# Separate buffer for the RMS-normalised rows, with projection, gram, gelu and residual steps reordered on the PE, ACT and DVE queues

A Trainium2 kernel in raw Bass, reviewed for correctness before it was run.

## The reference

~~~python
import numpy as np
import jax
import jax.numpy as jnp
def _softmax(x, axis=-1):
    return jax.nn.softmax(x, axis=axis)
def _gelu(x):
    return jax.nn.gelu(x, approximate=True)
def _silu(x):
    return jax.nn.silu(x)
def _sigmoid(x):
    return jax.nn.sigmoid(x)
def _layernorm(x, axis=-1, eps=1e-05):
    m = jnp.mean(x, axis=axis, keepdims=True)
    v = jnp.var(x, axis=axis, keepdims=True)
    return (x - m) / jnp.sqrt(v + eps)
def _scatter_add(tgt, idx, src, axis=0):
    return tgt.at[idx].add(src)
def _segment_sum(src, seg, n):
    return jax.ops.segment_sum(src, seg, n)
kernel_name = 'mk_seq_preln_d1_jaxref_r4_49629d'
def setup_inputs(seed: int=0):
    np.random.seed(seed)
    _w = jnp.asarray
    def _L0_attn_setup():
        import jax, jax.numpy as jnp
        import numpy as np
        B, S, D, H, DFF = (4, 512, 256, 16, 1024)
        HD = D // H
        def rmsnorm(x, scale, eps=1e-06):
            var = jnp.mean(jnp.square(x), axis=-1, keepdims=True)
            return x * jax.lax.rsqrt(var + eps) * scale
        def gdn_attention(x, wq, bq, wk, bk, wv, bv, wbeta, bbeta, wo, bo):
            b, s, _ = x.shape
            q = (x @ wq + bq).reshape(b, s, H, HD)
            k = (x @ wk + bk).reshape(b, s, H, HD)
            v = (x @ wv + bv).reshape(b, s, H, HD)
            k = k / (jnp.linalg.norm(k, axis=-1, keepdims=True) + 1e-06)
            beta = jax.nn.sigmoid(x @ wbeta + bbeta)[..., None]
            q = jnp.transpose(q, (1, 0, 2, 3))
            k = jnp.transpose(k, (1, 0, 2, 3))
            v = jnp.transpose(v, (1, 0, 2, 3))
            beta = jnp.transpose(beta, (1, 0, 2, 3))
            def _step(Sm, inputs):
                q_t, k_t, v_t, beta_t = inputs
                Sk = jnp.einsum('bhde,bhe->bhd', Sm, k_t)
                delta = v_t - Sk
                Sm = Sm + beta_t[..., None] * jnp.einsum('bhd,bhe->bhde', delta, k_t)
                o_t = jnp.einsum('bhde,bhe->bhd', Sm, q_t)
                return (Sm, o_t)
            S0 = jnp.zeros((b, H, HD, HD), x.dtype)
            _, outputs = jax.lax.scan(_step, S0, (q, k, v, beta))
            outputs = jnp.transpose(outputs, (1, 0, 2, 3)).reshape(b, s, D)
            return outputs @ wo + bo
        key = jax.random.key(seed)
        ks = jax.random.split(key, 16)
        s = 1.0 / np.sqrt(D)
        inp = {'x': jax.random.normal(ks[0], (B, S, D), jnp.float32), 'wq': jax.random.normal(ks[1], (D, D), jnp.float32) * s, 'bq': jnp.zeros((D,), jnp.float32), 'wk': jax.random.normal(ks[2], (D, D), jnp.float32) * s, 'bk': jnp.zeros((D,), jnp.float32), 'wv': jax.random.normal(ks[3], (D, D), jnp.float32) * s, 'bv': jnp.zeros((D,), jnp.float32), 'wbeta': jax.random.normal(ks[4], (D, H), jnp.float32) * s, 'bbeta': jnp.zeros((H,), jnp.float32), 'wo': jax.random.normal(ks[5], (D, D), jnp.float32) * s, 'bo': jnp.zeros((D,), jnp.float32), 'w1': jax.random.normal(ks[6], (D, DFF), jnp.float32) * s, 'b1': jnp.zeros((DFF,), jnp.float32), 'w2': jax.random.normal(ks[7], (DFF, D), jnp.float32) * (1.0 / np.sqrt(DFF)), 'b2': jnp.zeros((D,), jnp.float32), 'ln1_scale': jnp.ones((D,), jnp.float32), 'ln2_scale': jnp.ones((D,), jnp.float32)}
        return inp
    _L0_attn_in = _L0_attn_setup()
    def _L0_ffn_setup():
        import jax, jax.numpy as jnp
        import numpy as np
        R = 64
        key = jax.random.key(seed)
        k1, k2, k3 = jax.random.split(key, 3)
        B, S, D_IN, D_OUT = (8, 1024, 256, 256)
        x = jax.random.normal(k1, (B, S, D_IN), dtype=jnp.float32)
        weight = jax.random.normal(k2, (D_OUT, D_IN), dtype=jnp.float32) * (1.0 / np.sqrt(D_IN))
        disha = jax.random.normal(k3, (R, D_OUT), dtype=jnp.float32) * 0.01
        return {'x': x, 'weight': weight, 'disha': disha}
    _L0_ffn_in = _L0_ffn_setup()
    _d = {'L0_attn_x': _L0_attn_in['x'], 'L0_attn_wq': _L0_attn_in['wq'], 'L0_attn_bq': _L0_attn_in['bq'], 'L0_attn_wk': _L0_attn_in['wk'], 'L0_attn_bk': _L0_attn_in['bk'], 'L0_attn_wv': _L0_attn_in['wv'], 'L0_attn_bv': _L0_attn_in['bv'], 'L0_attn_wbeta': _L0_attn_in['wbeta'], 'L0_attn_bbeta': _L0_attn_in['bbeta'], 'L0_attn_wo': _L0_attn_in['wo'], 'L0_attn_bo': _L0_attn_in['bo'], 'L0_attn_w1': _L0_attn_in['w1'], 'L0_attn_b1': _L0_attn_in['b1'], 'L0_attn_w2': _L0_attn_in['w2'], 'L0_attn_b2': _L0_attn_in['b2'], 'L0_attn_ln1_scale': _L0_attn_in['ln1_scale'], 'L0_attn_ln2_scale': _L0_attn_in['ln2_scale'], 'L0_ffn_weight': _L0_ffn_in['weight'], 'L0_ffn_disha': _L0_ffn_in['disha']}
    _x0 = _d['L0_attn_x']
    _d['L0_attn_x'] = jax.random.normal(jax.random.fold_in(jax.random.key(seed), 1), (16, 512, 256), dtype=_x0.dtype)
    del _x0
    return _d
def reference(L0_attn_x, L0_attn_wq, L0_attn_bq, L0_attn_wk, L0_attn_bk, L0_attn_wv, L0_attn_bv, L0_attn_wbeta, L0_attn_bbeta, L0_attn_wo, L0_attn_bo, L0_attn_w1, L0_attn_b1, L0_attn_w2, L0_attn_b2, L0_attn_ln1_scale, L0_attn_ln2_scale, L0_ffn_weight, L0_ffn_disha):
    def _L0_attn_ref(x, wq, bq, wk, bk, wv, bv, wbeta, bbeta, wo, bo, w1, b1, w2, b2, ln1_scale, ln2_scale):
        import jax, jax.numpy as jnp
        import numpy as np
        B, S, D, H, DFF = (4, 512, 256, 16, 1024)
        HD = D // H
        def rmsnorm(x, scale, eps=1e-06):
            var = jnp.mean(jnp.square(x), axis=-1, keepdims=True)
            return x * jax.lax.rsqrt(var + eps) * scale
        def gdn_attention(x, wq, bq, wk, bk, wv, bv, wbeta, bbeta, wo, bo):
            b, s, _ = x.shape
            q = (x @ wq + bq).reshape(b, s, H, HD)
            k = (x @ wk + bk).reshape(b, s, H, HD)
            v = (x @ wv + bv).reshape(b, s, H, HD)
            k = k / (jnp.linalg.norm(k, axis=-1, keepdims=True) + 1e-06)
            beta = jax.nn.sigmoid(x @ wbeta + bbeta)[..., None]
            q = jnp.transpose(q, (1, 0, 2, 3))
            k = jnp.transpose(k, (1, 0, 2, 3))
            v = jnp.transpose(v, (1, 0, 2, 3))
            beta = jnp.transpose(beta, (1, 0, 2, 3))
            def _step(Sm, inputs):
                q_t, k_t, v_t, beta_t = inputs
                Sk = jnp.einsum('bhde,bhe->bhd', Sm, k_t)
                delta = v_t - Sk
                Sm = Sm + beta_t[..., None] * jnp.einsum('bhd,bhe->bhde', delta, k_t)
                o_t = jnp.einsum('bhde,bhe->bhd', Sm, q_t)
                return (Sm, o_t)
            S0 = jnp.zeros((b, H, HD, HD), x.dtype)
            _, outputs = jax.lax.scan(_step, S0, (q, k, v, beta))
            outputs = jnp.transpose(outputs, (1, 0, 2, 3)).reshape(b, s, D)
            return outputs @ wo + bo
        residual = x
        h = rmsnorm(x, ln1_scale)
        h = gdn_attention(h, wq, bq, wk, bk, wv, bv, wbeta, bbeta, wo, bo)
        x = h + residual
        residual = x
        h = rmsnorm(x, ln2_scale)
        h = jax.nn.gelu(h @ w1 + b1) @ w2 + b2
        return h + residual
    def _L0_ffn_ref(x, weight, disha):
        import jax, jax.numpy as jnp
        import numpy as np
        R = 64
        result = jnp.einsum('bsd,od->bso', x, weight)
        r = disha.shape[0]
        pooled = x.reshape(*x.shape[:-1], x.shape[-1] // r, r).sum(axis=-2)
        return result + pooled @ disha
    x = L0_attn_x
    x = x + _L0_attn_ref(_layernorm(x, axis=-1), L0_attn_wq, L0_attn_bq, L0_attn_wk, L0_attn_bk, L0_attn_wv, L0_attn_bv, L0_attn_wbeta, L0_attn_bbeta, L0_attn_wo, L0_attn_bo, L0_attn_w1, L0_attn_b1, L0_attn_w2, L0_attn_b2, L0_attn_ln1_scale, L0_attn_ln2_scale)
    x = x + _L0_ffn_ref(_layernorm(x, axis=-1), L0_ffn_weight, L0_ffn_disha)
    return x
_drawn_inputs = setup_inputs
def setup_inputs(seed=0):
    import zlib
    import numpy as np
    out = dict(_drawn_inputs(seed))
    spreads = {'L0_attn_bq': (0.0, 0.1),
     'L0_attn_bk': (0.0, 0.1),
     'L0_attn_bv': (0.0, 0.1),
     'L0_attn_bbeta': (0.0, 0.311),
     'L0_attn_bo': (0.0, 0.29),
     'L0_attn_b1': (0.0, 0.432),
     'L0_attn_b2': (0.0, 0.268),
     'L0_attn_ln1_scale': (1.0, 0.2),
     'L0_attn_ln2_scale': (1.0, 0.2)}
    factors = {}
    for name, (base, spread) in spreads.items():
        noise = np.random.default_rng([zlib.crc32(name.encode()), seed]).standard_normal(out[name].shape)
        drawn = base * np.exp(spread * noise) if base else spread * noise
        out[name] = jnp.asarray(drawn.astype(out[name].dtype))
    for name, factor in factors.items():
        out[name] = (out[name] * factor).astype(out[name].dtype)
    return out
~~~

## The kernel before

This version passed the check below.

Parts that the change does not touch are left out, as marked.

~~~python
from contextlib import ExitStack
import concourse.bass as bass
from concourse import mybir
F32 = mybir.dt.float32
F16 = mybir.dt.float16
ALU = mybir.AluOpType
ACT = mybir.ActivationFunctionType
P = 128
B, S, D, H, FF = 16, 512, 256, 16, 1024
E = D // H
C = 32
CHUNKS = S // C
G4 = 4
BG = B // G4
KT = D // P
MT = FF // P
Q4 = 4
HH = 2
UN = BG * KT * HH
LN = B * KT * HH
SEL = P // LN
Q2 = Q4 // SEL
RH = G4 // 2
HN = RH * P
EPS_LN, EPS_RMS, EPS_K = 1e-5, 1e-6, 1e-6
R64 = 64
assert LN * SEL == P and BG * C == P and Q4 * C == P
class Rota:
    def __init__(self, banks, filled, act_read, dve_read, phases, done):
        self.banks, self.sems = banks, (filled, act_read, dve_read)
        self.done = done
        self.at, self.per = {}, {}
        kinds = [list(phases.values())[-1][-1][1]] * len(banks)
        for ph, fills in phases.items():
            counts = [[0, 0, 0] for _ in banks]
            for i, (name, kind) in enumerate(fills):
                b = i % len(banks)
                self.at[name] = (ph, b, tuple(counts[b]), kinds[b], kind)
                counts[b][0] += 1
# ... lines 40 to 73 left out
def gated_delta_block(nc, A):
    x, out = A["L0_attn_x"], A["out"]
    ctx = ExitStack()
    with ctx:
        def sb(name, shape, dt=F32):
            return ctx.enter_context(nc.sbuf_tensor(name, shape, dt))
        def sem(name):
            return ctx.enter_context(nc.semaphore(name))
# ... lines 82 to 133 left out
        kj = sb("kj", [P, 2, BG * KT, C], F16)
        tblk = sb("tblk", [P, 2, UN, Q4, C], F16)
        bw = 2 * BG * KT * P
        def head_blocks(name):
            flat = sb(name, [P, HH * (bw + E)], F16)
            blocks = flat[:, 0:HH * bw].rearrange("p (h z u n) -> p h z u n", h=HH, z=2, n=P)
            diag = flat[:, :].rearrange("p (h w) -> p h w", h=HH)[:, :, 0:bw].rearrange("p h (v n) -> p h v n", n=P)
            return flat, blocks, diag
        kjb_flat, kjb, kjb_diag = head_blocks("kjb")
        ub_flat, ub, ub_diag = head_blocks("ub")
        of = sb("of", [P, 2, G4, KT, P], F16)
        xd = sb("xd", [P, 2, G4, D])
        rsd, nmr = sb("rsd", [P, 2, G4]), sb("nmr", [P, 2, G4])
        x1 = sb("x1", [P, G4, D])
        ssq, sdr, rdr = sb("ssq", [P, G4]), sb("sdr", [P, G4]), sb("rdr", [P, G4])
        hd = sb("hd", [P, 2, KT, B * C], F16)
        ge = sb("ge", [P, 2, 2, HN])
        gg = sb("gg", [P, 2, MT, HN], F16)
        mv2, sdy, rdy = sb("mv2", [P, G4, 2]), sb("sdy", [P, G4]), sb("rdy", [P, G4])
        bn6d = sb("bn6d", [P, G4, 6])
        ps = [ctx.enter_context(nc.psum_tensor(f"ps{i}", [P, 512], F32)) for i in range(8)]
        state, ubank, xbank = ps[0], ps[1], [ps[2], ps[3]]
        wa_loaded, wb_loaded = sem("wa_loaded"), sem("wb_loaded")
        setup_pool, setup_act = sem("setup_pool"), sem("setup_act")
        setup_dve, setup_pe = sem("setup_dve"), sem("setup_pe")
        x_loaded, stats_ready, sd1_ready = sem("x_loaded"), sem("stats_ready"), sem("sd1_ready")
        ms_ready, sd2_ready, hs_ready = sem("ms_ready"), sem("sd2_ready"), sem("hs_ready")
        rn_ready, knhi_ready = sem("rn_ready"), sem("knhi_ready")
        kn_split, kblk_ready, beta_ready = sem("kn_split"), sem("kblk_ready"), sem("beta_ready")
        phi_ready, p_ready = sem("phi_ready"), sem("p_ready")
# ... lines 164 to 203 left out
        def tokens(ap, c, b):
            return ap.rearrange("(r b) t d -> b t r d", b=BG)[b, bass.ds(c * C, C), :, :]
        def mm3(out_, lh, rh, first, last=True, skip=False):
            passes = ((0, 0), (0, 1), (1, 0))
            for n, (a, b) in enumerate(passes):
# ... lines 209 to 211 left out
        def turn64(out_, in_, hp):
            if hp.start == 0:
                return nc.tensor.transpose(out_[hp], in_, ident[hp, hp])
            return nc.tensor.matmul(out_[hp], in_, ident[hp, hp], start=True, stop=True)
        def sp_load_a(sp, c, first=False):
            if not first:
                sp.wait_ge(*ra.on_filled("hT1", c - 1))
# ... lines 219 to 230 left out
        def pe_turn(pe, a):
            for h in range(2):
                n = f"hT{h}"
                pe.wait_ge(hs_ready, a * G4 + (h + 1) * RH)
                pe.wait_ge(*ra.on_free(n, a))
                for r in range(RH):
# ... lines 237 to 330 left out
        def pe_u(pe, c, r):
# ... lines 332 to 342 left out
            ins.then_inc(u_filled, 1)
        def pe_s_and_o(pe, c, k, r):
            pe.wait_ge(ublk_ready, c * G4 + r + 1)
            pe.wait_ge(p_ready, c * G4 + r + 1)
# ... lines 347 to 354 left out
            for b in range(BG):
                for g in range(KT):
                    for hh in range(HH):
                        s = (b * KT + g) * 2 * C + C
                        ins = mm3(xbank[r % 2][:, s:s + C], lambda z: ub[:, hh, z, b * KT + g, :],
                                  lambda z: pt[:, z, k, g, r * BG + b, hh, :], False, True, True)
            ins.then_inc(o_filled, 1)
        def add_row(out_, which):
            nc.tensor.matmul(out_, ones_row[:, :], bias_rows[:, 0, which, :], start=True, stop=False)
            nc.tensor.matmul(out_, ones_row[:, :], bias_rows[:, 1, which, :], start=False, stop=False)
        def pe_out_proj(pe, d, h):
            n = f"x1{h}"
            pe.wait_ge(o_ready, d * G4 + (h + 1) * RH)
            pe.wait_ge(*rd.on_free(n, d))
            for r in range(RH):
                add_row(rd.bank(n)[:, r * D:(r + 1) * D], 0)
                for t in range(KT):
                    ins = mm3(rd.bank(n)[:, r * D:(r + 1) * D], lambda z: of[:, z, h * RH + r, t, :],
                              lambda z: wo[:, z, t, :], False, t == KT - 1)
            ins.then_inc(rd.filled(n), 1)
        def pe_turn_d(pe, d, tag, ready):
            for h in range(2):
                n = f"{tag}{h}"
                pe.wait_ge(ready, d * G4 + (h + 1) * RH)
                pe.wait_ge(*rd.on_free(n, d))
                for r in range(RH):
                    for t in range(KT):
                        s = (r * KT + t) * P
                        ins = nc.tensor.transpose(rd.bank(n)[:, s:s + P], x1[:, h * RH + r, t * P:(t + 1) * P],
                                                  ident[:, :])
                ins.then_inc(rd.filled(n), 1)
        def pe_w1(pe, d, h, fills):
            pe.wait_ge(*rd.on_dve(f"h1{h}", d))
            for m2 in fills:
                n = f"w1{h}{m2}"
                pe.wait_ge(*rd.on_free(n, d))
                for j in range(2):
                    m = m2 * 2 + j
                    for t in range(KT):
                        ins = mm3(rd.bank(n)[:, j * HN:(j + 1) * HN], lambda z: w1[:, z, t, m * P:(m + 1) * P],
                                  lambda z: hd[:, z, t, h * HN:(h + 1) * HN], t == 0, t == KT - 1)
                ins.then_inc(rd.filled(n), 1)
        def pe_w2(pe, d, h, r, half):
            n = f"w2{h}"
            if r == 0 and half == 0:
                pe.wait_ge(*rd.on_free(n, d))
                pe.wait_ge(gl_ready[h], d * 4 + 4)
            if half == 0:
                add_row(rd.bank(n)[:, r * D:(r + 1) * D], 1)
            for m in range(half * MT // 2, (half + 1) * MT // 2):
                ins = mm3(rd.bank(n)[:, r * D:(r + 1) * D], lambda z: gg[:, z, m, r * P:(r + 1) * P],
                          lambda z: w2[:, z, m, :], False, m == MT - 1)
            if r == RH - 1 and half == 1:
                ins.then_inc(rd.filled(n), 1)
        def pe_ffn(pe, d):
            for h in range(2):
                n = f"ff{h}"
                pe.wait_ge(*rd.on_dve(f"h2{h}", d))
                pe.wait_ge(*rd.on_free(n, d))
                for r in range(RH):
                    s = (h * RH + r) * P
                    for t in range(KT):
                        ins = mm3(rd.bank(n)[:, r * D:(r + 1) * D], lambda z: hd[:, z, t, s:s + P],
                                  lambda z: wffn[:, z, t, :], t == 0, t == KT - 1)
                ins.then_inc(rd.filled(n), 1)
        def pe_chunk(pe, c, k, t=True, a=True, d=True, o=True):
            if a:
                pe_project(pe, c + 1, "k")
                pe_project(pe, c + 1, "q")
            if o:
                pe_turn_d(pe, c - 2, "h2", hs2_ready)
            if a:
                pe_norms(pe, c + 1)
                pe_project(pe, c + 1, "v")
                pe_norms_back(pe, c + 1)
            if o:
                pe_ffn(pe, c - 2)
            if a:
                pe_beta(pe, c + 1)
            if d:
                pe_out_proj(pe, c - 1, 0)
                pe_out_proj(pe, c - 1, 1)
            if a:
                pe_gram(pe, c + 1, 0)
            if d:
                pe_turn_d(pe, c - 1, "h1", hs1_ready)
            if a:
                pe_gram(pe, c + 1, 1)
            if d:
                pe_w1(pe, c - 1, 0, [0])
            if a:
                pe_gram(pe, c + 1, 2)
            if d:
                pe_w1(pe, c - 1, 0, [1])
            if a:
                pe_gram(pe, c + 1, 3)
            if d:
                pe_w1(pe, c - 1, 0, [2])
            pe_ksqs(pe, c, k, 0)
            if d:
                pe_w1(pe, c - 1, 0, [3])
            if a:
                pe_lanes(pe, c + 1, [0, 1])
# ... lines 458 to 462 left out
            if d:
                pe_w2(pe, c - 1, 0, 0, 0)
            pe_u(pe, c, 0)
            if d:
                pe_w2(pe, c - 1, 0, 0, 1)
            pe_s_and_o(pe, c, k, 0)
            pe_u(pe, c, 1)
            if d:
                pe_w2(pe, c - 1, 0, 1, 0)
            pe_ksqs(pe, c, k, 2)
            if d:
                pe_w2(pe, c - 1, 0, 1, 1)
            pe_s_and_o(pe, c, k, 1)
            pe_u(pe, c, 2)
            if d:
                pe_w1(pe, c - 1, 1, [0, 1])
            pe_ksqs(pe, c, k, 3)
            if d:
                pe_w1(pe, c - 1, 1, [2, 3])
            pe_s_and_o(pe, c, k, 2)
            pe_u(pe, c, 3)
            if d:
                pe_w2(pe, c - 1, 1, 0, 0)
                pe_w2(pe, c - 1, 1, 0, 1)
            pe_s_and_o(pe, c, k, 3)
            if t:
                pe_turn(pe, c + 2)
            if d:
                pe_w2(pe, c - 1, 1, 1, 0)
                pe_w2(pe, c - 1, 1, 1, 1)
        def row_halves(bank):
            return bank[:, :].rearrange("p (r t n) -> p t r n", r=RH, t=KT)
        def col_halves(tile, z, h):
            return tile[:, z, :, h * HN:(h + 1) * HN].rearrange("p t (r n) -> p t r n", r=RH)
        def act_norm1(act, a):
            act.wait_ge(stats_ready, a + 1)
            nc.scalar.activation(sd1[:, :], mv[:, :, 1], ACT.Sqrt, bias=eps_ln[:, 0:1]).then_inc(sd1_ready, 1)
# ... lines 500 to 546 left out
        def act_gram(act, a, r):
            for g in range(KT):
# ... lines 549 to 552 left out
                nc.scalar.activation(dst[:, r * BG:(r + 1) * BG, g, :, :], src,
                                     ACT.Copy).then_inc(ra.act_read(n), 1)
        def act_p_high(act, a, k, r):
            act.wait_ge(*ra.on_dve(f"G{r}0", a))
            act.wait_ge(*ra.on_dve(f"G{r}1", a))
# ... lines 558 to 594 left out
        def act_o(act, c, r, d):
            act.wait_ge(o_filled, c * G4 + r + 1)
            if d:
                act.wait_ge(*rd.on_filled(f"x1{r // RH}", c - 1))
            src = xbank[r % 2][:, :].rearrange("p (b g s) -> p g b s", b=BG, g=KT)[:, :, :, C:2 * C]
            dst = of[:, 0, r, :, :].rearrange("p g (b t) -> p g b t", b=BG)
            nc.scalar.activation(dst, src, ACT.Copy).then_inc(oh_ready, 1)
        def act_layer_norm(act, d, k):
            act.wait_ge(xd_loaded, d * (16 * BG) + 16 * BG)
# ... lines 604 to 607 left out
        def act_squares(act, d):
            for r in range(G4):
                act.wait_ge(*rd.on_dve(f"x1{r // RH}", d))
                nc.scalar.activation(ge[:, r // 2, r % 2, :], x1[:, r, :], ACT.Square,
                                     accum_out=ssq[:, r:r + 1]).then_inc(ssq_ready, 1)
# ... lines 613 to 615 left out
        def act_turned_d(act, d, tag):
            for h in range(2):
                n = f"{tag}{h}"
                act.wait_ge(*rd.on_filled(n, d))
                nc.scalar.activation(col_halves(hd, 0, h), row_halves(rd.bank(n)),
                                     ACT.Copy).then_inc(rd.act_read(n), 1)
        def act_gelu(act, d, h, fills):
            for m2 in fills:
                n = f"w1{h}{m2}"
# ... lines 625 to 639 left out
        def act_chunk(act, c, k, t=True, a=True, d=True, o=True):
# ... lines 641 to 647 left out
            if o:
                act_turned_d(act, c - 2, "h2")
            if a:
                act_norms(act, c + 1)
                act_values(act, c + 1, 1 - k)
            if d:
                act_layer_norm(act, c - 1, 1 - k)
            if a:
                act_keys_high(act, c + 1, 1 - k)
                act_beta(act, c + 1)
            if d:
                act_squares(act, c - 1)
            if a:
                act_tanh(act, c + 1)
                act_gram(act, c + 1, 0)
            if d:
                act_turned_d(act, c - 1, "h1")
            if a:
                act_p_high(act, c + 1, 1 - k, 0)
                act_gram(act, c + 1, 1)
            if d:
                act_gelu(act, c - 1, 0, [0])
            if a:
                act_p_high(act, c + 1, 1 - k, 1)
                act_gram(act, c + 1, 2)
            if d:
                act_gelu(act, c - 1, 0, [1])
            if a:
                act_p_high(act, c + 1, 1 - k, 2)
                act_gram(act, c + 1, 3)
            if d:
                act_gelu(act, c - 1, 0, [2])
            if a:
                act_p_high(act, c + 1, 1 - k, 3)
            act_r(act, c, 0)
            if d:
                act_gelu(act, c - 1, 0, [3])
            if a:
                act_lanes(act, c + 1)
            act_r(act, c, 1)
            act_t(act, c)
            act_t_blocks(act, c, 0)
            act_u(act, c, 0)
            act_t_blocks(act, c, 1)
            act_o(act, c, 0, d)
            act_u(act, c, 1)
            act_t_blocks(act, c, 2)
            act_r(act, c, 2)
            act_o(act, c, 1, d)
            act_u(act, c, 2)
            if d:
                act_gelu(act, c - 1, 1, [0, 1])
            act_t_blocks(act, c, 3)
            act_r(act, c, 3)
            if d:
                act_gelu(act, c - 1, 1, [2, 3])
            if t:
                act_norm1(act, c + 2)
            act_o(act, c, 2, d)
            act_u(act, c, 3)
            if t:
                act_norm2(act, c + 2)
            act_o(act, c, 3, d)
            if t:
                act_turned(act, c + 2)
        V = nc.vector
        def dve_keep_norm(dve, n, k, d):
# ... lines 715 to 717 left out
            V.scalar_tensor_tensor(out=nmr[:, k, :], in0=mv[:, :, 0], scalar=-1.0, in1=rstd[:, :],
                                   op0=ALU.mult, op1=ALU.mult).then_inc(dve_step, own.one())
            dve.wait_ge(dve_step, own.n)
        def dve_norm1(dve, a):
# ... lines 722 to 728 left out
        def dve_norm2(dve, a):
            dve.wait_ge(sd1_ready, a + 1)
            V.reciprocal(rstd[:, :], sd1[:, :]).then_inc(dve_step, own.one())
            dve.wait_ge(dve_step, own.n)
            V.tensor_tensor(ms[:, :], mv[:, :, 1], rstd[:, :], ALU.mult).then_inc(dve_step, own.one())
            dve.wait_ge(dve_step, own.n)
            V.tensor_tensor(ms[:, :], ms[:, :], rstd[:, :], ALU.mult).then_inc(dve_step, own.one())
            dve.wait_ge(dve_step, own.n)
            V.tensor_scalar(ms[:, :], ms[:, :], EPS_RMS, None, ALU.add).then_inc(ms_ready, 1)
        def dve_norm3(dve, a):
            dve.wait_ge(sd2_ready, a + 1)
            V.reciprocal(rr[:, :], sd2[:, :]).then_inc(dve_step, own.one())
            dve.wait_ge(dve_step, own.n)
            V.tensor_tensor(rr[:, :], rr[:, :], rstd[:, :], ALU.mult).then_inc(dve_step, own.one())
            dve.wait_ge(dve_step, own.n)
            for r in range(G4):
                V.tensor_scalar(xa[:, r, :], xa[:, r, :], mv[:, r, 0:1], rr[:, r:r + 1],
                                ALU.subtract, ALU.mult).then_inc(hs_ready, 1)
        def dve_turned(dve, a):
            for h in range(2):
# ... lines 749 to 759 left out
        def dve_norms(dve, a):
            for g in range(KT):
                dve.wait_ge(*ra.on_act(f"ks{g}", a))
            V.tensor_scalar(sdk[:, :, :], sdk[:, :, :], EPS_K, None, ALU.add).then_inc(dve_step, own.one())
            dve.wait_ge(dve_step, own.n)
            V.reciprocal(rnk[:, :, :], sdk[:, :, :]).then_inc(dve_step, own.one())
# ... lines 766 to 769 left out
        def dve_beta(dve, a):
            dve.wait_ge(tanh_ready, a + 1)
            V.tensor_scalar(beta_f[:, :], beta_f[:, :], 0.5, 0.5, ALU.mult, ALU.add).then_inc(dve_step, own.one())
            dve.wait_ge(dve_step, own.n)
            V.transpose(beta_t[:, :, :].rearrange("p b t -> p (b t)"), beta_f[:, :]).then_inc(dve_step, own.one())
            dve.wait_ge(dve_step, own.n)
            V.tensor_copy(beta_j[:, :].rearrange("p (b g) -> p b g", g=KT * HH),
                          beta_t[:, :, 0:KT * HH]).then_inc(beta_ready, 1)
        def dve_keys(dve, a):
            for g in range(KT):
                n = f"kr{g}"
                dve.wait_ge(*ra.on_filled(n, a))
                V.tensor_tensor(kraw[:, g, :], kraw[:, g, :], ra.bank(n)[:, :], ALU.mult).then_inc(ra.dve_read(n), 1)
        def dve_keys_low(dve, a, k):
            dve.wait_ge(knhi_ready, a * KT + KT)
            V.tensor_tensor(kq[:, 1, k, 0, :, :], kraw[:, :, :], kq[:, 0, k, 0, :, :],
                            ALU.subtract).then_inc(kn_split, 1)
            dve.wait_ge(kn_split, a + 1)
        def dve_key_blocks(dve, a, k, r, first=False):
            if not (first and r < 2):
                dve.wait_ge(*ra.on_filled(f"G{(r - 2) % G4}1", a if r >= 2 else a - 1))
            for z in range(2):
                src = kq[:, z, k, :, :, r * P:(r + 1) * P].rearrange("p w g (b t) -> p w g b t", b=BG)
                for hh in range(HH):
                    V.tensor_scalar(kqm[:, r % 2, z, :, hh, :, :].rearrange("p (g b) w t -> p w g b t", g=KT), src,
                                    par_col[:, hh:hh + 1], None, ALU.mult)
            if not (first and r == 0):
                dve.wait_ge(*ra.on_filled(f"G{(r - 1) % G4}1", a if r else a - 1))
            src = kq[:, :, k, 0, :, r * P:(r + 1) * P].rearrange("p z g (b t) -> p z g b t", b=BG)
            for q in range(Q4):
                ins = V.tensor_scalar(kblk[:, :, :, q, :].rearrange("p z (g b) t -> p z g b t", g=KT), src,
                                      quad_col[:, q:q + 1], None, ALU.mult)
            ins.then_inc(kblk_ready, 1)
        def dve_p_mask(dve, a, r):
            dve.wait_ge(p_ready, a * G4 + r)
            for g in range(KT):
                n = f"G{r}{g}"
                dve.wait_ge(*ra.on_act(n, a))
                src = ra.bank(n)[:, :].rearrange("p (u s) -> p u s", s=2 * C)[:, :, C:2 * C]
                V.tensor_tensor(ptmp[:, g, :, :], src, causal[:, :].unsqueeze(1).to_broadcast([P, BG * HH, C]),
                                ALU.mult).then_inc(ra.dve_read(n), 1)
        def dve_p_low(dve, a, k, r):
            dve.wait_ge(phi_ready, a * G4 + r + 1)
            V.tensor_tensor(p_part(1, k, r), ptmp[:, :, :, :], p_part(0, k, r), ALU.subtract).then_inc(p_ready, 1)
        def dve_state(dve, c):
            dve.wait_ge(sh_ready, c + 1)
            V.tensor_tensor(st[:, 1, :], state[:, :], st[:, 0, :], ALU.subtract).then_inc(dve_step, own.one())
            dve.wait_ge(dve_step, own.n)
        def dve_s_blocks(dve, c, r):
            dve.wait_ge(ksqs_done, c * G4 + r)
            for z in range(2):
# ... lines 821 to 875 left out
        def dve_o(dve, c, r):
            dve.wait_ge(oh_ready, c * G4 + r + 1)
            src = xbank[r % 2][:, :].rearrange("p (b g s) -> p g b s", b=BG, g=KT)[:, :, :, C:2 * C]
            dst = of[:, :, r, :, :].rearrange("p z g (b t) -> p z g b t", b=BG)
            V.tensor_tensor(dst[:, 1], src, dst[:, 0], ALU.subtract).then_inc(o_ready, 1)
        def dve_x1(dve, d, h):
            dve.wait_ge(lnx_ready, d + 1)
            n = f"x1{h}"
            dve.wait_ge(*rd.on_filled(n, d))
            rs = slice(h * RH, (h + 1) * RH)
            V.tensor_tensor(x1[:, rs, :], rd.bank(n)[:, :].rearrange("p (r d) -> p r d", r=RH), x1[:, rs, :],
                            ALU.add).then_inc(rd.dve_read(n), 1)
        def dve_residual(dve, d, k):
            dve.wait_ge(*rd.on_dve("x10", d))
            dve.wait_ge(*rd.on_dve("x11", d))
            V.tensor_tensor(xd[:, k, :, :], xd[:, k, :, :], x1[:, :, :], ALU.add).then_inc(dve_step, own.one())
        def dve_rms(dve, d):
            dve.wait_ge(sdr_ready, d + 1)
            V.reciprocal(rdr[:, :], sdr[:, :]).then_inc(dve_step, own.one())
            dve.wait_ge(dve_step, own.n)
            for r in range(G4):
                V.tensor_scalar(x1[:, r, :], x1[:, r, :], rdr[:, r:r + 1], None, ALU.mult).then_inc(hs1_ready, 1)
        def dve_turned_d(dve, d, tag):
            for h in range(2):
                n = f"{tag}{h}"
                dve.wait_ge(*rd.on_act(n, d))
                V.tensor_tensor(col_halves(hd, 1, h), row_halves(rd.bank(n)), col_halves(hd, 0, h),
                                ALU.subtract).then_inc(rd.dve_read(n), 1)
        def dve_gelu(dve, d, fills):
            for m2 in fills:
                dve.wait_ge(*rd.on_act(f"w11{m2}", d))
                ms2 = slice(m2 * 2, m2 * 2 + 2)
                V.tensor_tensor(gg[:, 1, ms2, :], ge[:, m2 % 2, :, :], gg[:, 0, ms2, :],
                                ALU.subtract).then_inc(gl_ready[1], 1)
        def dve_y(dve, d, k, h):
            n = f"w2{h}"
            dve.wait_ge(*rd.on_filled(n, d))
            rs = slice(h * RH, (h + 1) * RH)
            V.tensor_tensor(xd[:, k, rs, :], rd.bank(n)[:, :].rearrange("p (r d) -> p r d", r=RH), xd[:, k, rs, :],
                            ALU.add).then_inc(rd.dve_read(n), 1)
            dve.wait_ge(*rd.on_dve(n, d))
# ... lines 917 to 923 left out
        def dve_y_norm(dve, d, k):
# ... lines 925 to 927 left out
            for r in range(G4):
                V.tensor_scalar(x1[:, r, :], xd[:, k, r, :], mv2[:, r, 0:1], rdy[:, r:r + 1],
                                ALU.subtract, ALU.mult).then_inc(hs2_ready, 1)
        def dve_out(dve, d, k):
            for h in range(2):
# ... lines 933 to 937 left out
        def dve_chunk(dve, c, k, t=True, a=True, d=True, o=True):
            n, l = c + 1, c - 1
            dve_state(dve, c)
            dve_s_blocks(dve, c, 0)
            if o:
                dve_y_norm(dve, c - 2, k)
            if a:
                dve_queries(dve, n, 1 - k)
            if o:
                dve_turned_d(dve, c - 2, "h2")
            if a:
                dve_norms(dve, n)
                dve_keys(dve, n)
            if o:
                dve_out(dve, c - 2, k)
            if a:
                dve_keys_low(dve, n, 1 - k)
                dve_key_blocks(dve, n, 1 - k, 0)
            if d:
                dve_x1(dve, l, 0)
            if d:
                dve_x1(dve, l, 1)
                dve_residual(dve, l, 1 - k)
                dve_rms(dve, l)
            if a:
                dve_key_blocks(dve, n, 1 - k, 1)
                dve_p_mask(dve, n, 0)
            if d:
                dve_turned_d(dve, l, "h1")
            if not d:
                dve_p_low(dve, n, 1 - k, 0)
            if a:
                dve_key_blocks(dve, n, 1 - k, 2)
                dve_p_mask(dve, n, 1)
            if not d:
                dve_p_low(dve, n, 1 - k, 1)
            if a:
                dve_key_blocks(dve, n, 1 - k, 3)
                dve_p_mask(dve, n, 2)
                dve_keep_norm(dve, n, 1 - k, d)
                dve_beta(dve, n)
            if not d:
                dve_p_low(dve, n, 1 - k, 2)
            if a:
                dve_p_mask(dve, n, 3)
            if not d:
                dve_p_low(dve, n, 1 - k, 3)
            dve_r(dve, c, k, 0)
            dve_r_low(dve, c, 0)
            dve_s_blocks(dve, c, 1)
            dve_kj(dve, c, k, 0)
            dve_r(dve, c, k, 1)
            dve_r_low(dve, c, 1)
            dve_t(dve, c)
            dve_t_blocks(dve, c, 0)
            dve_s_blocks(dve, c, 2)
            dve_u(dve, c, 0)
            dve_t_blocks(dve, c, 1)
            dve_kj(dve, c, k, 1)
            dve_o(dve, c, 0)
            dve_u(dve, c, 1)
            dve_t_blocks(dve, c, 2)
            dve_r(dve, c, k, 2)
            dve_r_low(dve, c, 2)
            dve_s_blocks(dve, c, 3)
            if d:
                dve_y(dve, l, 1 - k, 0)
            dve_kj(dve, c, k, 2)
            dve_o(dve, c, 1)
            dve_u(dve, c, 2)
            dve_t_blocks(dve, c, 3)
            if d:
                dve_gelu(dve, l, [0, 1])
            if t:
                dve_norm1(dve, c + 2)
            dve_r(dve, c, k, 3)
            dve_r_low(dve, c, 3)
            if d:
                dve_gelu(dve, l, [2, 3])
            if t:
                dve_norm2(dve, c + 2)
            dve_kj(dve, c, k, 3)
            dve_o(dve, c, 2)
            dve_u(dve, c, 3)
            if t:
# ... lines 1023 to 1033 left out
        def pool_gelu(pool, d, m2):
            pool.wait_ge(*rd.on_act(f"w10{m2}", d))
            ms2 = slice(m2 * 2, m2 * 2 + 2)
            nc.gpsimd.tensor_tensor(gg[:, 1, ms2, :], ge[:, m2 % 2, :, :], gg[:, 0, ms2, :],
                                    ALU.subtract).then_inc(gl_ready[0], 1)
        def pool_chunk(pool, c, k, a=True, d=True):
            for r in range(G4):
                if a and d:
# ... lines 1042 to 1044 left out
            if a:
                pool_inverse(pool, c + 1)
        def pool_inverse(pool, a, first=False):
            g = nc.gpsimd
            if not first:
# ... lines 1050 to 1055 left out
            g.tensor_tensor(al[:, :, :, :], al[:, :, :, :], beta_i.unsqueeze(3).to_broadcast([P, C, Q2, C]),
                            ALU.mult).then_inc(pool_step, pown.one())
            g.memset(tl[:, :, :, :].rearrange("p i q m -> p (i q m)"), 0.0).then_inc(pool_step, pown.one())
            pool.wait_ge(pool_step, pown.n)
# ... lines 1060 to 1065 left out
            for j in range(C - 1):
# ... lines 1067 to 1069 left out
                g.tensor_tensor(tmp, al[:, j + 1:C, :, j:j + 1].to_broadcast(shape),
                                tl[:, j:j + 1, :, 0:cols].to_broadcast(shape), ALU.mult).then_inc(pool_step, pown.one())
                pool.wait_ge(pool_step, pown.n)
                dst = tl[:, j + 1:C, :, 0:cols]
# ... lines 1074 to 1104 left out
        def _(sp):
            sp_load_a(sp, 0, True)
            for dst, src in loads_a:
                sp.dma_start(dst, src, allow_slow_non_contiguous=True).then_inc(wa_loaded, 16)
            sp.wait_ge(setup_pool, 1)
            for dst, src in late:
                sp.dma_start(dst, src).then_inc(wa_loaded, 16)
            for dst, src in loads_b:
                sp.dma_start(dst, src, allow_slow_non_contiguous=True).then_inc(wb_loaded, 16)
            sp_load_a(sp, 1)
            sp_load_d(sp, 0, 0)
# ... lines 1116 to 1128 left out
        def _(pool):
# ... lines 1130 to 1150 left out
            g.affine_select(out=quad_col[:, :], in_=quad_col[:, :], compare_op=ALU.is_ge, fill=0.0, base=0,
                                 pattern=[[-C, Q4]], channel_multiplier=1).then_inc(pool_step, pown.one())
            pool.wait_ge(pool_step, pown.n)
            g.affine_select(out=quad_col[:, :], in_=quad_col[:, :], compare_op=ALU.is_ge, fill=0.0,
                                 base=C - 1, pattern=[[C, Q4]], channel_multiplier=-1).then_inc(pool_step, pown.one())
            pool.wait_ge(pool_step, pown.n)
            for q in range(Q4):
# ... lines 1158 to 1240 left out
        def _(pe):
# ... lines 1242 to 1259 left out
                pe_gram(pe, 0, r)
            pe_lanes(pe, 0, range(4))
            pe_lanes_beta(pe, 0)
            pe_turn(pe, 1)
            pe_chunk(pe, 0, 0, d=False, o=False)
            pe_chunk(pe, 1, 1, o=False)
            with pe.Fori(1, CHUNKS // 2 - 1) as p:
                pe_chunk(pe, p * 2, 0)
                pe_chunk(pe, p * 2 + 1, 1)
            pe_chunk(pe, CHUNKS - 2, 0, t=False)
            pe_chunk(pe, CHUNKS - 1, 1, t=False, a=False)
            last = CHUNKS - 1
            pe_turn_d(pe, last - 1, "h2", hs2_ready)
            pe_ffn(pe, last - 1)
            pe_out_proj(pe, last, 0)
            pe_out_proj(pe, last, 1)
            pe_turn_d(pe, last, "h1", hs1_ready)
            for h in range(2):
                pe_w1(pe, last, h, range(4))
                for r in range(RH):
                    pe_w2(pe, last, h, r, 0)
                    pe_w2(pe, last, h, r, 1)
            pe_turn_d(pe, last, "h2", hs2_ready)
            pe_ffn(pe, last)
        @block.vector
        def _(dve):
            dve.wait_ge(setup_pool, 2)
            V.memset(wb_pad.rearrange("p t h -> p (t h)"), 0.0).then_inc(dve_step, own.one())
            dve_norm1(dve, 0)
            dve.wait_ge(wa_loaded, 16 * (len(loads_a) + len(late)))
            V.tensor_scalar(beta_bias[:, :], beta_bias[:, :], 0.5, None, ALU.mult)
            for t in range(KT):
                for w in range(3):
                    V.tensor_scalar(sq_in[:, w, t, :], sq_in[:, w, t, :], ln_cols[:, 0, t:t + 1], None, ALU.mult)
                src = wb_in[:, t, :].rearrange("p (g q h) -> p q g h", g=KT, q=Q4)
                dst = wb_pad[:, t, :].rearrange("p (q s) -> p q s", q=Q4)[:, :, 0:4].rearrange(
                    "p q (g h) -> p q g h", g=KT)
                ins = V.tensor_scalar(dst, src, ln_cols[:, 0, t:t + 1], None, ALU.mult)
            ins.then_inc(setup_dve, 1)
            dve_norm2(dve, 0)
# ... lines 1300 to 1308 left out
            for t in range(KT):
                V.tensor_scalar(w1_in[:, t, :], w1_in[:, t, :], ln_cols[:, 1, t:t + 1], None, ALU.mult)
            dve.wait_ge(setup_pe, 1)
            for t in range(KT):
                ins = V.tensor_tensor(sq_in[:, 5, t, :], ps[6][:, t * D:(t + 1) * D], dish, ALU.add)
            ins.then_inc(setup_dve, 1)
            dve_norms(dve, 0)
            dve_keys(dve, 0)
            dve_beta(dve, 0)
            dve.wait_ge(setup_act, 2)
            V.tensor_tensor(wo[:, 1, :, :], sq_in[:, 3], wo[:, 0, :, :], ALU.subtract)
            V.tensor_tensor(wffn[:, 1, :, :], sq_in[:, 5], wffn[:, 0, :, :], ALU.subtract)
            V.tensor_tensor(bias_rows[:, 1, :, :], bias_in[:, :, :], bias_rows[:, 0, :, :], ALU.subtract)
            V.tensor_tensor(w1[:, 1, :, :], w1_in, w1[:, 0, :, :], ALU.subtract)
            V.tensor_tensor(w2[:, 1, :, :], w2_in, w2[:, 0, :, :], ALU.subtract).then_inc(setup_dve, 1)
            dve_keys_low(dve, 0, 0)
            for r in range(G4):
                dve_key_blocks(dve, 0, 0, r, True)
                dve_p_mask(dve, 0, r)
            dve_norm1(dve, 1)
            dve_norm2(dve, 1)
            dve_norm3(dve, 1)
            dve_turned(dve, 1)
            dve_chunk(dve, 0, 0, d=False, o=False)
            dve_chunk(dve, 1, 1, o=False)
            dve.wait_ge(dve_step, own.n)
            dve.sem_clear(dve_step)
            own.n = 0
            with dve.Fori(1, CHUNKS // 2 - 1) as p:
                dve_chunk(dve, p * 2, 0)
# ... lines 1339 to 1341 left out
                own.n = 0
            dve_chunk(dve, CHUNKS - 2, 0, t=False)
            dve_chunk(dve, CHUNKS - 1, 1, t=False, a=False)
            last = CHUNKS - 1
# ... lines 1346 to 1360 left out
_INS = ['L0_attn_x', 'L0_attn_wq', 'L0_attn_bq', 'L0_attn_wk', 'L0_attn_bk', 'L0_attn_wv', 'L0_attn_bv',
        'L0_attn_wbeta', 'L0_attn_bbeta', 'L0_attn_wo', 'L0_attn_bo', 'L0_attn_w1', 'L0_attn_b1', 'L0_attn_w2',
        'L0_attn_b2', 'L0_attn_ln1_scale', 'L0_attn_ln2_scale', 'L0_ffn_weight', 'L0_ffn_disha']
def kernel(**inputs):
# ... lines 1365 to 1370 left out
    for name in _INS:
        a = _np.ascontiguousarray(inputs[name])
        arrays[f"in_{name}_dram"] = a
        args[name] = nc.dram_tensor(f"in_{name}_dram", a.shape, _mybir.dt.from_np(a.dtype), kind="ExternalInput").ap()
    args["out"] = nc.dram_tensor("out_0_dram", (16, 512, 256), _mybir.dt.float32, kind="ExternalOutput").ap()
# ... lines 1376 to 1379 left out
~~~

## The change

The RMS-normalised rows go into `hs1`, a view of the gelu scratch `ge`, instead of overwriting `x1`. This frees `dve_residual` from running before `dve_rms`, so it moves off the path to the `h1` transposes. Key preparation is split into `dve_key_halves` and `dve_key_blocks`, so that `dve_p_mask` releases the gram banks earlier, and ACT runs `act_p_high` directly after each gram copy. The second half's first W1 fills, with their gelus, start earlier in the recurrence, and part of a W2 product moves behind the last state update.

~~~diff
--- before.py
+++ after.py
@@ -23,9 +23,9 @@
 RH = G4 // 2
 HN = RH * P
 EPS_LN, EPS_RMS, EPS_K = 1e-5, 1e-6, 1e-6
 R64 = 64
-assert LN * SEL == P and BG * C == P and Q4 * C == P
+assert D == HN and LN * SEL == P and BG * C == P and Q4 * C == P
 class Rota:
     def __init__(self, banks, filled, act_read, dve_read, phases, done):
         self.banks, self.sems = banks, (filled, act_read, dve_read)
         self.done = done
@@ -147,8 +147,9 @@
         x1 = sb("x1", [P, G4, D])
         ssq, sdr, rdr = sb("ssq", [P, G4]), sb("sdr", [P, G4]), sb("rdr", [P, G4])
         hd = sb("hd", [P, 2, KT, B * C], F16)
         ge = sb("ge", [P, 2, 2, HN])
+        hs1 = ge[:, :, :, :].rearrange("p a j n -> p (a j) n")
         gg = sb("gg", [P, 2, MT, HN], F16)
         mv2, sdy, rdy = sb("mv2", [P, G4, 2]), sb("sdy", [P, G4]), sb("rdy", [P, G4])
         bn6d = sb("bn6d", [P, G4, 6])
         ps = [ctx.enter_context(nc.psum_tensor(f"ps{i}", [P, 512], F32)) for i in range(8)]
@@ -371,17 +372,17 @@
                 for t in range(KT):
                     ins = mm3(rd.bank(n)[:, r * D:(r + 1) * D], lambda z: of[:, z, h * RH + r, t, :],
                               lambda z: wo[:, z, t, :], False, t == KT - 1)
             ins.then_inc(rd.filled(n), 1)
-        def pe_turn_d(pe, d, tag, ready):
+        def pe_turn_d(pe, d, tag, src, ready):
             for h in range(2):
                 n = f"{tag}{h}"
                 pe.wait_ge(ready, d * G4 + (h + 1) * RH)
                 pe.wait_ge(*rd.on_free(n, d))
                 for r in range(RH):
                     for t in range(KT):
                         s = (r * KT + t) * P
-                        ins = nc.tensor.transpose(rd.bank(n)[:, s:s + P], x1[:, h * RH + r, t * P:(t + 1) * P],
+                        ins = nc.tensor.transpose(rd.bank(n)[:, s:s + P], src[:, h * RH + r, t * P:(t + 1) * P],
                                                   ident[:, :])
                 ins.then_inc(rd.filled(n), 1)
         def pe_w1(pe, d, h, fills):
             pe.wait_ge(*rd.on_dve(f"h1{h}", d))
@@ -421,9 +422,9 @@
             if a:
                 pe_project(pe, c + 1, "k")
                 pe_project(pe, c + 1, "q")
             if o:
-                pe_turn_d(pe, c - 2, "h2", hs2_ready)
+                pe_turn_d(pe, c - 2, "h2", x1, hs2_ready)
             if a:
                 pe_norms(pe, c + 1)
                 pe_project(pe, c + 1, "v")
                 pe_norms_back(pe, c + 1)
@@ -436,9 +437,9 @@
                 pe_out_proj(pe, c - 1, 1)
             if a:
                 pe_gram(pe, c + 1, 0)
             if d:
-                pe_turn_d(pe, c - 1, "h1", hs1_ready)
+                pe_turn_d(pe, c - 1, "h1", hs1, hs1_ready)
             if a:
                 pe_gram(pe, c + 1, 1)
             if d:
                 pe_w1(pe, c - 1, 0, [0])
@@ -471,21 +472,23 @@
                 pe_w2(pe, c - 1, 0, 1, 0)
             pe_ksqs(pe, c, k, 2)
             if d:
                 pe_w2(pe, c - 1, 0, 1, 1)
+                pe_w1(pe, c - 1, 1, [0])
             pe_s_and_o(pe, c, k, 1)
             pe_u(pe, c, 2)
             if d:
-                pe_w1(pe, c - 1, 1, [0, 1])
+                pe_w1(pe, c - 1, 1, [1])
             pe_ksqs(pe, c, k, 3)
             if d:
                 pe_w1(pe, c - 1, 1, [2, 3])
             pe_s_and_o(pe, c, k, 2)
             pe_u(pe, c, 3)
             if d:
                 pe_w2(pe, c - 1, 1, 0, 0)
+            pe_s_and_o(pe, c, k, 3)
+            if d:
                 pe_w2(pe, c - 1, 1, 0, 1)
-            pe_s_and_o(pe, c, k, 3)
             if t:
                 pe_turn(pe, c + 2)
             if d:
                 pe_w2(pe, c - 1, 1, 1, 0)
@@ -659,27 +662,28 @@
                 act_squares(act, c - 1)
             if a:
                 act_tanh(act, c + 1)
                 act_gram(act, c + 1, 0)
+            if a:
+                act_p_high(act, c + 1, 1 - k, 0)
             if d:
                 act_turned_d(act, c - 1, "h1")
             if a:
-                act_p_high(act, c + 1, 1 - k, 0)
                 act_gram(act, c + 1, 1)
+            if a:
+                act_p_high(act, c + 1, 1 - k, 1)
             if d:
                 act_gelu(act, c - 1, 0, [0])
             if a:
-                act_p_high(act, c + 1, 1 - k, 1)
                 act_gram(act, c + 1, 2)
+                act_p_high(act, c + 1, 1 - k, 2)
             if d:
                 act_gelu(act, c - 1, 0, [1])
             if a:
-                act_p_high(act, c + 1, 1 - k, 2)
                 act_gram(act, c + 1, 3)
+                act_p_high(act, c + 1, 1 - k, 3)
             if d:
                 act_gelu(act, c - 1, 0, [2])
-            if a:
-                act_p_high(act, c + 1, 1 - k, 3)
             act_r(act, c, 0)
             if d:
                 act_gelu(act, c - 1, 0, [3])
             if a:
@@ -692,12 +696,14 @@
             act_o(act, c, 0, d)
             act_u(act, c, 1)
             act_t_blocks(act, c, 2)
             act_r(act, c, 2)
+            if d:
+                act_gelu(act, c - 1, 1, [0])
             act_o(act, c, 1, d)
             act_u(act, c, 2)
             if d:
-                act_gelu(act, c - 1, 1, [0, 1])
+                act_gelu(act, c - 1, 1, [1])
             act_t_blocks(act, c, 3)
             act_r(act, c, 3)
             if d:
                 act_gelu(act, c - 1, 1, [2, 3])
@@ -784,16 +790,17 @@
             dve.wait_ge(knhi_ready, a * KT + KT)
             V.tensor_tensor(kq[:, 1, k, 0, :, :], kraw[:, :, :], kq[:, 0, k, 0, :, :],
                             ALU.subtract).then_inc(kn_split, 1)
             dve.wait_ge(kn_split, a + 1)
-        def dve_key_blocks(dve, a, k, r, first=False):
+        def dve_key_halves(dve, a, k, r, first=False):
             if not (first and r < 2):
                 dve.wait_ge(*ra.on_filled(f"G{(r - 2) % G4}1", a if r >= 2 else a - 1))
             for z in range(2):
                 src = kq[:, z, k, :, :, r * P:(r + 1) * P].rearrange("p w g (b t) -> p w g b t", b=BG)
                 for hh in range(HH):
                     V.tensor_scalar(kqm[:, r % 2, z, :, hh, :, :].rearrange("p (g b) w t -> p w g b t", g=KT), src,
                                     par_col[:, hh:hh + 1], None, ALU.mult)
+        def dve_key_blocks(dve, a, k, r, first=False):
             if not (first and r == 0):
                 dve.wait_ge(*ra.on_filled(f"G{(r - 1) % G4}1", a if r else a - 1))
             src = kq[:, :, k, 0, :, r * P:(r + 1) * P].rearrange("p z g (b t) -> p z g b t", b=BG)
             for q in range(Q4):
@@ -893,9 +900,9 @@
             dve.wait_ge(sdr_ready, d + 1)
             V.reciprocal(rdr[:, :], sdr[:, :]).then_inc(dve_step, own.one())
             dve.wait_ge(dve_step, own.n)
             for r in range(G4):
-                V.tensor_scalar(x1[:, r, :], x1[:, r, :], rdr[:, r:r + 1], None, ALU.mult).then_inc(hs1_ready, 1)
+                V.tensor_scalar(hs1[:, r, :], x1[:, r, :], rdr[:, r:r + 1], None, ALU.mult).then_inc(hs1_ready, 1)
         def dve_turned_d(dve, d, tag):
             for h in range(2):
                 n = f"{tag}{h}"
                 dve.wait_ge(*rd.on_act(n, d))
@@ -951,30 +958,33 @@
             if o:
                 dve_out(dve, c - 2, k)
             if a:
                 dve_keys_low(dve, n, 1 - k)
+                dve_key_halves(dve, n, 1 - k, 0)
                 dve_key_blocks(dve, n, 1 - k, 0)
             if d:
                 dve_x1(dve, l, 0)
-            if d:
                 dve_x1(dve, l, 1)
-                dve_residual(dve, l, 1 - k)
+            if a:
+                dve_key_halves(dve, n, 1 - k, 1)
+                dve_p_mask(dve, n, 0)
+                dve_key_blocks(dve, n, 1 - k, 1)
+            if d:
                 dve_rms(dve, l)
-            if a:
-                dve_key_blocks(dve, n, 1 - k, 1)
-                dve_p_mask(dve, n, 0)
+            if not d:
+                dve_p_low(dve, n, 1 - k, 0)
+            if a:
+                dve_key_halves(dve, n, 1 - k, 2)
+                dve_p_mask(dve, n, 1)
+                dve_key_blocks(dve, n, 1 - k, 2)
             if d:
                 dve_turned_d(dve, l, "h1")
             if not d:
-                dve_p_low(dve, n, 1 - k, 0)
-            if a:
-                dve_key_blocks(dve, n, 1 - k, 2)
-                dve_p_mask(dve, n, 1)
-            if not d:
                 dve_p_low(dve, n, 1 - k, 1)
             if a:
+                dve_key_halves(dve, n, 1 - k, 3)
+                dve_p_mask(dve, n, 2)
                 dve_key_blocks(dve, n, 1 - k, 3)
-                dve_p_mask(dve, n, 2)
                 dve_keep_norm(dve, n, 1 - k, d)
                 dve_beta(dve, n)
             if not d:
                 dve_p_low(dve, n, 1 - k, 2)
@@ -982,12 +992,14 @@
                 dve_p_mask(dve, n, 3)
             if not d:
                 dve_p_low(dve, n, 1 - k, 3)
             dve_r(dve, c, k, 0)
+            dve_s_blocks(dve, c, 1)
             dve_r_low(dve, c, 0)
-            dve_s_blocks(dve, c, 1)
             dve_kj(dve, c, k, 0)
             dve_r(dve, c, k, 1)
+            if d:
+                dve_residual(dve, l, 1 - k)
             dve_r_low(dve, c, 1)
             dve_t(dve, c)
             dve_t_blocks(dve, c, 0)
             dve_s_blocks(dve, c, 2)
@@ -1002,13 +1014,15 @@
             dve_s_blocks(dve, c, 3)
             if d:
                 dve_y(dve, l, 1 - k, 0)
             dve_kj(dve, c, k, 2)
+            if d:
+                dve_gelu(dve, l, [0])
             dve_o(dve, c, 1)
             dve_u(dve, c, 2)
             dve_t_blocks(dve, c, 3)
             if d:
-                dve_gelu(dve, l, [0, 1])
+                dve_gelu(dve, l, [1])
             if t:
                 dve_norm1(dve, c + 2)
             dve_r(dve, c, k, 3)
             dve_r_low(dve, c, 3)
@@ -1268,19 +1282,19 @@
                 pe_chunk(pe, p * 2 + 1, 1)
             pe_chunk(pe, CHUNKS - 2, 0, t=False)
             pe_chunk(pe, CHUNKS - 1, 1, t=False, a=False)
             last = CHUNKS - 1
-            pe_turn_d(pe, last - 1, "h2", hs2_ready)
+            pe_turn_d(pe, last - 1, "h2", x1, hs2_ready)
             pe_ffn(pe, last - 1)
             pe_out_proj(pe, last, 0)
             pe_out_proj(pe, last, 1)
-            pe_turn_d(pe, last, "h1", hs1_ready)
+            pe_turn_d(pe, last, "h1", hs1, hs1_ready)
             for h in range(2):
                 pe_w1(pe, last, h, range(4))
                 for r in range(RH):
                     pe_w2(pe, last, h, r, 0)
                     pe_w2(pe, last, h, r, 1)
-            pe_turn_d(pe, last, "h2", hs2_ready)
+            pe_turn_d(pe, last, "h2", x1, hs2_ready)
             pe_ffn(pe, last)
         @block.vector
         def _(dve):
             dve.wait_ge(setup_pool, 2)
@@ -1322,8 +1336,9 @@
             V.tensor_tensor(w1[:, 1, :, :], w1_in, w1[:, 0, :, :], ALU.subtract)
             V.tensor_tensor(w2[:, 1, :, :], w2_in, w2[:, 0, :, :], ALU.subtract).then_inc(setup_dve, 1)
             dve_keys_low(dve, 0, 0)
             for r in range(G4):
+                dve_key_halves(dve, 0, 0, r, True)
                 dve_key_blocks(dve, 0, 0, r, True)
                 dve_p_mask(dve, 0, r)
             dve_norm1(dve, 1)
             dve_norm2(dve, 1)
~~~

## The check

The check is the build for the chip, then a run in the instruction-level simulator with its race detector on. The run must end, and the outputs must be finite and agree with the reference within bounds. The ways it can end:

A. it passes
B. a data race: two accesses to the same memory (SBUF, PSUM or DRAM) that nothing orders, a PSUM bank conflict among them
C. a semaphore race: a wait that different increments can meet, or an increment or clear that is not ordered with a wait and can change what the wait sees
D. deadlock or hang: instructions wait on each other for ever, whether the build finds the cycle, the simulator stops, or the run times out
E. NaN or inf turns up in an output or on the way
F. wrong values: finite, but they differ from the reference by more than the check allows
G. a read of memory that was never written or still holds another tile's data, or an access out of bounds
H. the build refuses the kernel: no space, an operand or instruction that the hardware rules do not allow, or a check of the builder such as low-precision accumulation
I. the chip stops the program with an error

## The review, before the run

**`ge` seen as `hs1` (highest risk).** Both shapes hold four rows of 256 fp32, and `D == HN` is asserted.
- Before: `act_squares` writes all four rows. `dve_rms` starts with `dve.wait_ge(sdr_ready, d + 1)`, which ACT raises after the squares. The previous block's gelu reads on DVE precede `dve_x1`, which the squares wait for. The Pool reads are closed by `gl_ready[0]`, then PE's W2, then `dve_y`.
- After: PE transposes read `hs1` under `hs1_ready`. ACT waits for both `h1` fills in `act_turned_d` before any `act_gelu` overwrites `ge`.

**`x1`.** `dve_rms` no longer follows the residual's own wait. It still reads finished data: `x1` write, `rd.dve_read`, squares, `sdr_ready`, DVE. `x1` stays unscaled until `dve_y_norm`, which follows the moved residual on the same engine. The next `act_layer_norm` comes after the `h2` fill.

**`xd`.** `dve_residual` increments `dve_step`, and `dve_rms` used to wait on that. The next reader is `dve_y(…, 0)`, which waits for the `w20` fill. PE raises that fill after `pe_ksqs(…, 2)` and `pe_u(…, 0)`, which consume DVE blocks written after the residual. The order therefore holds through PE. The number of `dve_step` increments per chunk is unchanged, so the clear on each loop trip still balances.

**Gram pipeline.**
- `kqm` has two slots. `dve_key_halves(r)` waits for gram r-2.
- `kblk` has one slot. `dve_key_blocks(r)` waits for gram r-1.
- `kblk_ready` rises after both, in DVE order.
- `dve_p_mask(r)` waits for `p_ready` at 4a+r and for ACT's read of both banks.

**Deadlock trace, a and d true (least trusted place).** ACT now runs `p_high 1` before `gelu(0,[0])`.
1. `p_high 1` needs `p_mask 1`, which needs Pool's low part 0, which needs `p_high 0`. That one is already done.
2. `p_mask 1` also needs gram 1. Gram 1 follows the `h1` turn on PE, which needs `dve_rms`, which precedes it on DVE.
3. `gelu 0` needs `w100`, which needs `dve_turned_d`, which follows `p_mask 1` and `key_blocks 2`. Nothing points back.
4. `p_mask 2` needs low part 1, behind Pool's gelu 0. ACT issues gelu 0 before gram 2.
5. Step r=3 has the same shape.

This needs Pool to take low part r before gelu r. The visible `if a and d:` heading its loop agrees. The opposite order would lock at step 1.

**d false.** DVE issues `p_low r` after `p_mask r` and before `p_mask r+1`. The setup loop keeps halves, blocks, mask. With a false, all new gram calls are skipped.

**Second W1 half.** PE fill order in `rd` is unchanged: `w20`, `w110`, `w111`, `w112`, `w113`, `w21`.
- `w110` comes after every W2 matmul of half 0, so `gg` may be overwritten. PE had already waited for `gl_ready[0]` at 4d+4, so `ge` is free of Pool reads.
- ACT's `gelu(1,[0])` needs nothing from `act_o(1)`.
- DVE's gelu 0 follows `dve_y` and `dve_kj(2)` and precedes `dve_o(1)`.
- `pe_ksqs(3)` needs `dve_o(1)`, which depends on `pe_s_and_o(1)`, already issued.
- `gl_ready[1]` still gets four increments per block, and W2 half 1 waits for all four.

**W2 split.** `pe_w2(…, 1, 0, 1)` now follows `pe_s_and_o(3)`. The open group sits in an `rd` bank, while the state and output updates use `state` and `xbank`. W2 halves already straddled such work.

**Other moves.** `dve_s_blocks(c, 1)` waits for `ksqs_done`, and `dve_r(0)` consumes that same KS product, so running it before `dve_r_low(0)` adds no dependency. All visible `pe_turn_d` calls pass the new `src`. `hs1` is fp32, as the transpose needs. Arithmetic and rounding are unchanged, and no memory is read before it is written.

Remaining doubt lies in bodies not shown: the Pool loop, `act_gelu`, `dve_r` and `dve_r_low`.

A 88%, B 4%, C 1%, D 4%, E 0.5%, F 1%, G 0.5%, H 0.5%, I 0.5%.

Forecast: A

## The result

The version passed the check.

## An earlier try

An earlier version of this change deadlocked:

~~~text
DeadlockException: Deadlock detected!
simulate(): machine quiescent with 13 timeline(s) still parked — deadlock:
  core 0 I-102: parked on SemWait { wait: SyncWait { sync_type: semaphore, id: 152, ant_name: Some("a_filled1"), wait_mode: sem_ge_imm, wait_value: Some(27), wait_reg: None }, receive_overhead_ns: 0 }
  core 0 I-11720: parked on SemWait { wait: SyncWait { sync_type: semaphore, id: 154, ant_name: Some("a_act_read1"), wait_mode: sem_ge_imm, wait_value: Some(20), wait_reg: None }, receive_overhead_ns: 7 }
  core 0 I-11722: parked on DeviceAcquire { device: Engine { engine: DVE, component: WAIT_STAGE }, role: OTHER, parts: DeviceParts { mask: 65535, mode: 0 } }
  core 0 I-11724: parked on DeviceAcquire { device: Engine { engine: DVE, component: WAIT_STAGE }, role: OTHER, parts: DeviceParts { mask: 65535, mode: 0 } }
  core 0 I-11725: parked on DeviceAcquire { device: Engine { engine: DVE, component: WAIT_STAGE }, role: OTHER, parts: DeviceParts { mask: 65535, mode: 0 } }
  core 0 I-11726: parked on DeviceAcquire { device: Engine { engine: DVE, component: WAIT_STAGE }, role: OTHER, parts: DeviceParts { mask: 65535, mode: 0 } }
[cut]
~~~

From that version to this one:

~~~diff
--- before.py
+++ after.py
@@ -667,25 +667,25 @@
                 act_p_high(act, c + 1, 1 - k, 0)
             if d:
                 act_turned_d(act, c - 1, "h1")
             if a:
                 act_gram(act, c + 1, 1)
             if a:
                 act_p_high(act, c + 1, 1 - k, 1)
             if d:
                 act_gelu(act, c - 1, 0, [0])
+            if a:
                 act_gram(act, c + 1, 2)
-            if a:
                 act_p_high(act, c + 1, 1 - k, 2)
             if d:
                 act_gelu(act, c - 1, 0, [1])
+            if a:
                 act_gram(act, c + 1, 3)
-            if a:
                 act_p_high(act, c + 1, 1 - k, 3)
             if d:
                 act_gelu(act, c - 1, 0, [2])
             act_r(act, c, 0)
             if d:
                 act_gelu(act, c - 1, 0, [3])
             if a:
                 act_lanes(act, c + 1)
             act_r(act, c, 1)
~~~

## Why

**Guards on the ACT gram copies (decided by the earlier try).** The diff from the deadlocked version to this one only moves `act_gram(act, c + 1, 2)` and `act_gram(act, c + 1, 3)` from `if d:` to `if a:`. With both flags true the two versions issue the same ACT sequence. They differ only where the flags differ.

The visible PE and DVE calls show where that happens. Chunk 0 has `d=False` with `a` true, and chunk `CHUNKS - 1` has `a=False` with `d` true. ACT's own calls are left out and are taken to match.

In chunk 0 of the earlier try, DVE's code order is `dve_p_mask(dve, n, 1)`, then `dve_p_mask(dve, n, 2)`. ACT's code order is `act_p_high` 1, then `act_p_high` 2, with gram copy 2 absent between them.
- `dve_p_mask` 2 waits at `dve.wait_ge(*ra.on_act(n, a))` for an increment that ACT never issues.
- `act_p_high` 2 waits at `act.wait_ge(*ra.on_dve(f"G{r}0", a))` for that mask.

The printed wait on `a_act_read1` and the instructions behind it in the DVE wait stage fit this. The log does not name the engine of the waiting instruction, nor the gram that the count stands for. In chunk 15 the same slip would have made ACT issue copies of two grams that PE skips under `if a:`; that was not run.

**Position of `dve_rms`.** On PE, `pe_turn_d(pe, c - 1, "h1", hs1, hs1_ready)` stands before `pe_gram` 1. On DVE, `dve_rms` stands before `dve_p_mask(dve, n, 1)`. If the mask came first, it would wait for gram 1, which sits behind the turn. The turn would wait for `hs1_ready`, which DVE raises only later. Not run.

**ACT running `act_p_high` 1 before gelu 0.** `act_p_high` 1 needs mask 1, and mask 1 waits for `p_ready` at `a * G4 + r`, so it needs low part 0. In steady state Pool must therefore take low part 0 before its gelu 0. The Pool loop is left out. The pass agrees with that order, since the other order would lock.

**`hs1` on top of `ge`.** The squares write `ge`, and `dve_rms` starts at `dve.wait_ge(sdr_ready, d + 1)`. PE reads `hs1` after `hs1_ready`. ACT waits for both `h1` fills in `act_turned_d` before the first gelu writes `ge`. An `h1` turn still given `x1` would have transposed unscaled rows and given wrong values; not run.

**`dve_residual` moved later.** It reads `x1`, which `dve_rms` no longer overwrites. The next writer in DVE order is `dve_y_norm`, one chunk later. Its result in `xd` is read by `dve_y`, behind the `w20` fill. The same number of `dve_step` increments is issued per chunk.

**Early `pe_w1(pe, c - 1, 1, [0])`.** `gg` has no axis for the half, so half 1's gelu overwrites half 0's. The new call stands after `pe_w2(pe, c - 1, 0, 1, 1)`, the last reader of half 0. The Trainium skill, page "TensorE: Matmul & The Clock Gate", states that matmuls finish in program order, so the `w110` fill signal comes after those reads. For `gg` alone this place is later than the slices require: `dve_gelu` gives fill 0 the slice `m` 0 and 1, and that last W2 call reads `m` 4 to 7. It also keeps the `w20` fill ahead of `w110`, as in the version before.

**Not settled.** The bodies of the Pool loop, `act_gelu`, `dve_r` and `dve_r_low` are not printed in full. No run shows whether the new order is faster.

## On a chip

The Trainium skill, page "VectorE: DVE Perf Modes", says that the drain between two Vector instructions does not make it safe for DVE to read again what DVE wrote, such as `xd` between `dve_residual` and `dve_y`. Here the wait on the `w20` fill and many Vector instructions stand between the two, which rests on the code. No chip run is shown.

## The review in hindsight

The forecast was right. The main step was the engine-by-engine trace with both flags true, which the earlier try would have met as well, above all "That one is already done" for `p_high 0` and the finding that `gelu 0` follows `dve_turned_d`, so that nothing points back. It also named correctly what it could not see, the Pool order, and said which order would lock.

There is one real gap. The paragraph "**d false.**" follows DVE only: "DVE issues `p_low r` after `p_mask r` and before `p_mask r+1`." It does not check that ACT still issues every gram copy in that case. The earlier try failed exactly there, with the same DVE order and two copies under the wrong flag. "With a false, all new gram calls are skipped" is true, but it is stated without the guards being quoted. Reading the `if a:` lines above `act_gram` 2 and 3, once per flag combination, would have closed the point.

## What to carry to other kernels

When calls are regrouped under flags that drop pipeline stages, write out each engine's calls for every flag combination in use, the first and last chunks above all. The steady state can be identical while the prologue loses an increment that another engine waits for, as in the earlier try. For each call that raises a semaphore, compare its guard with the guard of the call that waits for it.
